# A change to a kernel

A Trainium2 kernel in Tile for eight cores. Each change is traced through the code before it is run; then its result is given, and at the end why.

## The inputs

From the reference program:

~~~python
kernel_name = 'mk_adj_resnorm_d2_adj_r2_ea862b'
~~~

The reference program's inputs, by name, type and shape, before any split over the cores:

~~~text
x: bfloat16 [4096, 256]
adj: bfloat16 [4096, 4096]
L0_gnn_W1: bfloat16 [256, 256]
L0_gnn_b1: bfloat16 [256]
L0_gnn_asrc1: bfloat16 [256]
L0_gnn_adst1: bfloat16 [256]
L0_gnn_W2: bfloat16 [256, 256]
L0_gnn_b2: bfloat16 [256]
L0_gnn_asrc2: bfloat16 [256]
L0_gnn_adst2: bfloat16 [256]
L1_gnn_wq0: bfloat16 [256, 256]
L1_gnn_bq0: bfloat16 [256]
L1_gnn_wk0: bfloat16 [256, 256]
L1_gnn_bk0: bfloat16 [256]
L1_gnn_wv0: bfloat16 [256, 256]
L1_gnn_bv0: bfloat16 [256]
L1_gnn_wres: bfloat16 [256, 256]
L1_gnn_bres: bfloat16 [256]
L1_gnn_wq1: bfloat16 [256, 256]
L1_gnn_bq1: bfloat16 [256]
L1_gnn_wk1: bfloat16 [256, 256]
L1_gnn_bk1: bfloat16 [256]
L1_gnn_wv1: bfloat16 [256, 256]
L1_gnn_bv1: bfloat16 [256]
~~~

## The kernel

This version passes the check below. Parts that the changes do not touch are left out, as marked.

~~~python
from contextlib import ExitStack
import concourse.bass as bass
import concourse.tile as tile
from concourse import mybir
BF = mybir.dt.bfloat16
F32 = mybir.dt.float32
ALU = mybir.AluOpType
ACTF = mybir.ActivationFunctionType
AX = mybir.AxisListType
GROUPS = [list(range(8))]
SAFE = 30.0
XW = 272
def input_shard_spec():
    return {"adj": (("core_a", "core_b", "hbm"), None)}
def kernel(tc, ins, outs):
    with ExitStack() as es:
        _body(tc, tc.nc, ins, outs[0], es)
def _weave(fg, bg, per):
    bg = iter(bg)
    for _ in fg:
        for _ in range(per):
            f = next(bg, None)
            if f is not None:
                f()
    for f in bg:
        f()
def _body(tc, nc, ins, out, es):
    V, S, G, T = nc.vector, nc.scalar, nc.gpsimd, nc.tensor
    keep = es.enter_context(tc.sbuf_pool(name="keep", bufs=1))
    work = es.enter_context(tc.sbuf_pool(name="work", bufs=2))
    ps_big = es.enter_context(tc.psum_pool(name="ps_big", bufs=2))
    ps_tp = es.enter_context(tc.psum_pool(name="ps_tp", bufs=2))
    ps_mi = es.enter_context(tc.psum_pool(name="ps_mi", bufs=2))
    def K(shape, dt, name):
        return keep.tile(shape, dt, name=name)
    def tp_tile():
        return ps_tp.tile([128, 1024], BF, name="tp")
    def mi_tile():
        return ps_mi.tile([128, 512], F32, name="mi")
    def big_tile():
        return ps_big.tile([128, 1024], F32, name="big")
    adjT = K([128, 4, 8, 512], BF, "adjT")
    h1a = [K([128, 8, XW], BF, f"h1a{r}") for r in range(4)]
    ident = K([128, 128], BF, "ident")
    ones = K([128, 128], BF, "ones")
    xown = K([128, 4, 256], BF, "xown")
# ... lines 47 to 53 stand in the diff
    pid = nc.sync.partition_id()
    G.memset(ident[:], 0.0)
    G.affine_select(out=ident[:], in_=ident[:], compare_op=ALU.not_equal, fill=1.0, base=0,
                    pattern=[[-1, 128]], channel_multiplier=1)
    G.memset(ones[:], 1.0)
    g_mask = ExitStack()
    gat = g_mask.enter_context(tc.sbuf_pool(name="gat", bufs=1))
    g_x = ExitStack()
    gx = g_x.enter_context(tc.sbuf_pool(name="gx", bufs=1))
    g_st = ExitStack()
    wst = es.enter_context(tc.sbuf_pool(name="wst", bufs=1, side="right"))
    early = g_st.enter_context(tc.sbuf_pool(name="early", bufs=1, side="right"))
    stage = g_st.enter_context(tc.sbuf_pool(name="stage", bufs=3, side="right"))
    defer1 = g_st.enter_context(tc.sbuf_pool(name="defer1", bufs=8, side="right"))
    mask = gat.tile([128, 4, 8, 512], BF, name="mask")
    h0a = [gx.tile([128, 8, XW], BF, name=f"h0a{r}") for r in range(4)]
# ... lines 70 to 80 stand in the diff
        nc.sync.dma_start(out=t[:], in_=ins[name][:].partition_broadcast(128))
        return t
    def load_wx(name):
        t = early.tile([128, 2, 258], BF, name="wx_" + name)
        nc.sync.dma_start(out=t[:, :, 0:256], in_=ins[name].rearrange("(c p) d -> p c d", p=128))
        return t
    def load_col(name):
        t = K([128, 2], BF, "c_" + name)
        nc.sync.dma_start(out=t[:], in_=ins[name].rearrange("(c p) -> p c", p=128), allow_slow_non_contiguous=True)
        return t
    nc.sync.dma_start(out=xown[:], in_=ins["x"][bass.ds(pid * 512, 512), :].rearrange("(r p) d -> p r d", p=128))
    W1 = load_wx("L0_gnn_W1")
    a1s, a1d, b1b = load_bc("L0_gnn_asrc1"), load_bc("L0_gnn_adst1"), load_bc("L0_gnn_b1")
    stages = []
    for R in range(8):
        st = stage.tile([128, 4, 512], BF, name="st")
        nc.sync.dma_start(out=st[:], in_=ins["adj"].rearrange("(r p) j -> p r j", p=128)[:, :, R * 512:(R + 1) * 512])
        stages.append(st)
        if R == 1:
            W2 = load_wx("L0_gnn_W2")
            a2s, a2d, b2b = load_bc("L0_gnn_asrc2"), load_bc("L0_gnn_adst2"), load_bc("L0_gnn_b2")
        if R == 0:
            adiag = early.tile([128, 4, 128], BF, name="adiag")
            for r in range(4):
                nc.sync.dma_start(out=adiag[:, r, :],
                                  in_=ins["adj"][r * 128:(r + 1) * 128, bass.ds(pid * 512 + r * 128, 128)])
    wq = [load_w(f"L1_gnn_wq{i}", wst) for i in range(2)]
    wk = [load_w(f"L1_gnn_wk{i}", wst) for i in range(2)]
# ... lines 109 to 116 stand in the diff
            for k, a in enumerate((a_s, a_d)):
                junk = work.tile([128, 256], F32, name="y4", bufs=4)
                V.scalar_tensor_tensor(out=junk[:], in0=Wm[:, c, 0:256], scalar=1.0, in1=a[:], op0=ALU.mult,
                                       op1=ALU.mult, accum_out=wc[:, c, k:k + 1])
        lo = K([128, 2, 2], BF, "wlo" + tag)
        V.tensor_copy(out=Wm[:, :, 256:258], in_=wc[:])
        V.tensor_tensor(out=lo[:], in0=wc[:], in1=Wm[:, :, 256:258], op=ALU.subtract)
        return lo
    def score_rows(Wm, lo, tag):
        wh = K([128, 2, 2], F32, "wh" + tag)
        wl = K([128, 2, 2], F32, "wl" + tag)
        V.tensor_copy(out=wh[:], in_=Wm[:, :, 256:258])
        V.tensor_copy(out=wl[:], in_=lo[:])
        rep = K([128, 2, 2, 128], BF, "wrep" + tag)
        for k in range(2):
            for c in range(2):
                S.activation(out=rep[:, k, c, :], in_=ones[:], func=ACTF.Copy, scale=(wh if k == 0 else wl)[:, c, 1:2])
        return rep
    def linear(Wm, lo, bb, xT, hs):
        ps = mi_tile()
        for c in range(2):
            T.matmul(ps[:, 0:258], xT[:, c, :], Wm[:, c, :], start=(c == 0), stop=False)
        for c in range(2):
            T.matmul(ps[:, 256:258], xT[:, c, :], lo[:, c, :], start=False, stop=(c == 1))
        V.tensor_tensor(out=hs[:, 0:256], in0=ps[:, 0:256], in1=bb[:], op=ALU.add)
        V.tensor_copy(out=scores_of(hs), in_=ps[:, 256:258])
    def scores_of(rows):
        return rows[..., 258:262].bitcast(F32)
    def tpose(src):
        tp = tp_tile()
        for c in range(2):
            T.transpose(tp[:, c * 128:(c + 1) * 128], src[:, c * 128:(c + 1) * 128], ident[:])
        return tp[:, 0:256].rearrange("p (c r) -> p c r", c=2)
    def ecopy(eng, out, in_):
        if eng is S:
            S.copy(out=out, in_=in_)
        else:
            eng.tensor_copy(out=out, in_=in_)
    def gather(cc, sem, dst, src):
        i32 = mybir.dt.int32
        inc = cc.remote_dma_broadcast_einops(dst.bitcast(i32), src.bitcast(i32), remote_sem=sem,
                                             repeat="R p f -> S p R f")
        cc.wait_inc(sem, inc, acquire=[dst])
    def flatT(t):
        return t.rearrange("p c i -> p (c i)")
    cc_stack = ExitStack()
    cc = cc_stack.enter_context(tc.collective(
        replica_groups=GROUPS, sems=8, shared_outs=[t[:] for t in h0a + h1a]))
    sems = list(cc.sems)
    def gat_g(xT4, rep, tag):
        ps = mi_tile()
        n = 0
        for c in range(2):
            for k in range(2):
                T.matmul(ps[:], rep[:, k, c, :], xT4[:, :, c, :], start=(n == 0), stop=(n == 3))
                n += 1
        Gt = gat.tile([128, 512], BF, name="G" + tag)
        S.activation(out=Gt[:], in_=ps[:], func=ACTF.Exp, scale=0.8)
        return Gt, ps
    def adj_block(b, eng=S):
        R, rr = b // 2, b % 2
        tp = tp_tile().rearrange("p (a i) -> p a i", a=2)
        for k in range(2):
            r = rr * 2 + k
            for rt in range(4):
                T.transpose(tp[:, k, rt * 128:(rt + 1) * 128], stages[R][:, rt, r * 128:(r + 1) * 128], ident[:])
        ecopy(eng, adjT[:, rr * 2:rr * 2 + 2, R, :], tp)
    def mask_block(b):
        R, rr = b // 2, b % 2
        V.tensor_scalar(out=mask[:, rr * 2:rr * 2 + 2, R, :], in0=adjT[:, rr * 2:rr * 2 + 2, R, :], scalar1=0.0,
                        scalar2=None, op0=ALU.not_equal)
    g_order = ExitStack()
    g_order.enter_context(tc.manual_schedule())
    G.memset(h0s[:, :, 256:XW], 1.0)
    xoT = early.tile([128, 4, 2, 128], BF, name="xoT")
# ... lines 192 to 207 stand in the diff
            junk = work.tile([128, 256], F32, name="y4", bufs=4)
            V.scalar_tensor_tensor(out=junk[:, 0:128], in0=adiag[:, r, :], scalar=1.0, in1=ident[:], op0=ALU.mult,
                                   op1=ALU.mult, accum_out=adj0[:, r:r + 1])
        V.tensor_scalar(out=adj0[:], in0=adj0[:], scalar1=0.0, scalar2=None, op0=ALU.is_equal)
    def gat_diag(sc, tag):
        ug = K([128, 3, 4], F32, "ug" + tag)
        S.activation(out=ug[:, 0, :], in_=sc[:, :, 0], func=ACTF.Exp)
        S.activation(out=ug[:, 1, :], in_=sc[:, :, 0], func=ACTF.Exp, scale=0.2)
        S.activation(out=ug[:, 2, :], in_=sc[:, :, 1], func=ACTF.Exp, scale=0.8)
        V.tensor_tensor(out=ug[:, 0, :], in0=ug[:, 0, :], in1=ug[:, 2, :], op=ALU.mult)
        V.tensor_tensor(out=ug[:, 0, :], in0=ug[:, 0, :], in1=ug[:, 1, :], op=ALU.max)
        V.tensor_tensor(out=ug[:, 0, :], in0=ug[:, 0, :], in1=adj0[:], op=ALU.mult)
        Dg = gat.tile([128, 4, 128], BF, name="Dg" + tag)
        for r in range(4):
            S.activation(out=Dg[:, r, :], in_=ident[:], func=ACTF.Copy, scale=ug[:, 0, r:r + 1])
        return Dg
    def key_factors(uv, gmx, ha, r):
        s = scores_of(ha[r])
        S.activation(out=uv[:, 0, r, :], in_=s[:, :, 0], func=ACTF.Exp)
        S.activation(out=uv[:, 1, r, :], in_=s[:, :, 0], func=ACTF.Exp, scale=0.2)
        S.mul(out=uv[:, 2, r, :], in_=s[:, :, 0], mul=0.8)
        S.mul(out=uv[:, 3, r, :], in_=s[:, :, 0], mul=0.2)
        V.tensor_reduce(out=gmx[:, r:r + 1], in_=s, axis=AX.XY, op=ALU.max, apply_absolute_value=True)
    def guard(maxes, tag):
        m = K([128, 1], F32, "gm" + tag)
        V.tensor_reduce(out=m[:], in_=maxes, axis=AX.X, op=ALU.max)
        ok = K([128, 1], BF, "gok" + tag)
        V.tensor_scalar(out=ok[:], in0=m[:], scalar1=SAFE, scalar2=None, op0=ALU.is_le)
# ... lines 236 to 243 stand in the diff
        nm = work.tile([128, 3, 4], F32, name="slow_m", bufs=1)
        V.tensor_copy(out=sd[:, 0, :], in_=sc[:, :, 1])
        V.tensor_scalar(out=sd[:, 1, :], in0=sc[:, :, 1], scalar1=0.2, scalar2=None, op0=ALU.mult)
        V.tensor_tensor(out=sd[:, 2, :], in0=sc[:, :, 0], in1=sc[:, :, 1], op=ALU.add)
        V.scalar_tensor_tensor(out=sd[:, 2, :], in0=sd[:, 2, :], scalar=0.2, in1=sd[:, 2, :], op0=ALU.mult, op1=ALU.max)
        V.tensor_scalar(out=nm[:, 0, :], in0=sd[:, 2, :], scalar1=-1.0, scalar2=None, op0=ALU.mult)
        def steps(use):
            with tc.For_i(0, 8) as R:
                bc = mi_tile()
                for r in range(4):
                    for q in range(2):
                        dg = work.tile([128, 128], BF, name="slow_d", bufs=2)
                        V.tensor_scalar(out=dg[:], in0=ident[:], scalar1=hl[q][:, r, bass.ds(R, 1)], scalar2=None,
                                        op0=ALU.mult)
                        T.matmul(bc[:, r * 128:(r + 1) * 128], ones[:], dg[:], start=(q == 0), stop=(q == 1))
                for rt in range(4):
                    S.activation(out=a[:], in_=bc[:], func=ACTF.Identity, bias=sd[:, 1, rt:rt + 1], scale=0.2)
                    V.scalar_tensor_tensor(out=a[:], in0=bc[:], scalar=sd[:, 0, rt:rt + 1], in1=a[:], op0=ALU.add,
                                           op1=ALU.max)
                    tp = tp_tile()
                    for r in range(4):
                        m = work.tile([128, 128], BF, name="slow_d", bufs=2)
                        V.tensor_copy(out=m[:], in_=mask[:, r, bass.ds(R, 1), rt * 128:(rt + 1) * 128]
                                      .rearrange("p a i -> p (a i)"))
                        T.transpose(tp[:, r * 128:(r + 1) * 128], m[:], ident[:])
                    pen = work.tile([128, 512], BF, name="E", bufs=6)
                    V.tensor_scalar(out=pen[:], in0=tp[:, 0:512], scalar1=-1.0, scalar2=1e30, op0=ALU.add, op1=ALU.mult)
                    V.tensor_tensor(out=a[:], in0=a[:], in1=pen[:], op=ALU.add)
                    use(R, rt)
        def row_max(R, rt):
            V.tensor_reduce(out=nm[:, 1, rt:rt + 1], in_=a[:], axis=AX.X, op=ALU.max, negate=True)
            V.tensor_tensor(out=nm[:, 0, rt:rt + 1], in0=nm[:, 0, rt:rt + 1], in1=nm[:, 1, rt:rt + 1], op=ALU.min)
        steps(row_max)
        V.tensor_tensor(out=nm[:, 2, :], in0=sd[:, 2, :], in1=nm[:, 0, :], op=ALU.add)
        S.activation(out=nm[:, 2, :], in_=nm[:, 2, :], func=ACTF.Exp)
        V.tensor_tensor(out=nm[:, 2, :], in0=nm[:, 2, :], in1=adj0[:], op=ALU.mult)
        for P in lateP:
            V.memset(P[:], 0.0)
        for rt in range(4):
            Zr = Z[rt // 2][:, rt % 2, 0:257]
# ... lines 284 to 288 left out
        def add_keys(R, rt):
            P = work.tile([128, 512], BF, name="E", bufs=6)
            S.activation(out=P[:], in_=a[:], func=ACTF.Exp, bias=nm[:, 0, rt:rt + 1], scale=1.0)
            tp = tp_tile()
            for r in range(4):
                T.transpose(tp[:, r * 128:(r + 1) * 128], P[:, r * 128:(r + 1) * 128], ident[:])
            PT = work.tile([128, 8, 128], BF, name="PT", bufs=3)
            V.tensor_copy(out=PT[:, 0:4, :], in_=tp[:, 0:512].rearrange("p (k i) -> p k i", k=4))
            for r in range(4):
                T.matmul(Z[rt // 2][:, rt % 2, 0:257], PT[:, r, :], x_of(r, R), start=False, stop=False)
        steps(add_keys)
        zero = work.tile([128, 128], BF, name="slow_d", bufs=2)
        V.memset(zero[:], 0.0)
        for rt in range(2 if lateP else 4):
            T.matmul(Z[rt // 2][:, rt % 2, 0:257], zero[:], x_own[:, rt, 0:257], start=False, stop=True)
    def edge_exp(Gt, sdb, uv, r, R, on_act):
        E = work.tile([128, 512], BF, name="E", bufs=6)
        col = [uv[:, k, r, R:R + 1] for k in range(4)]
        if on_act:
            t = work.tile([128, 512], F32, name="El", bufs=1)
            S.activation(out=t[:], in_=sdb[:], func=ACTF.Relu, bias=col[2], scale=0.8)
            S.activation(out=E[:], in_=t[:], func=ACTF.Exp, bias=col[3])
        else:
            V.tensor_scalar(out=E[:], in0=Gt[:], scalar1=col[0], scalar2=col[1], op0=ALU.mult, op1=ALU.max)
        return E
    def edge_mask(E, r, R, pool, on_pool):
        P = pool.tile([128, 512], BF, name="Pm")
        (G if on_pool else V).tensor_tensor(out=P[:], in0=E[:], in1=mask[:, r, R, :], op=ALU.mult)
        return P
    def edge_mm(Z, P, rts, x, first, last):
        for rt in rts:
            T.matmul(Z[rt // 2][:, rt % 2, 0:257], P[:, rt * 128:(rt + 1) * 128], x, start=first, stop=last)
    def z_tiles():
        return [big_tile().rearrange("p (a b) -> p a b", a=2) for _ in range(2)]
    def z_self(Z, Dg, xo):
        for r in range(4):
            T.matmul(Z[r // 2][:, r % 2, 0:257], Dg[:, r, :], xo[:, r, 0:257], start=False, stop=False)
    def gat_main(order, Z, Gt, sdb, uv, ha, pool, act_every, late_from, hooks):
# ... lines 327 to 332 stand in the diff
            first, last = n == 0, n == mms[-1]
            edge_mm(Z, P, range(4) if n < late_from else (0, 1), x, first, last)
# ... lines 335 to 341 stand in the diff
                f()
            if t < 32:
                r, R = order[t]
                Es[t] = edge_exp(Gt, sdb, uv, r, R, act_tile(t))
# ... lines 346 to 353 stand in the diff
        return late, lateP
    sc1, sc2 = scores_of(h0s), scores_of(h1s)
    uv1 = K([128, 4, 4, 8], F32, "uv1")
    gmx1 = K([128, 4], F32, "gmx1")
    Z = z_tiles()
    order1 = [(r, R) for r in range(4) for R in range(2)] + [(r, R) for R in range(2, 8) for r in range(4)]
# ... lines 360 to 378 stand in the diff
    def split_scores(src):
        hb = work.tile([128, 8], BF, name="slow_b", bufs=1)
        hl = [work.tile([128, 4, 8], F32, name=f"slow_h{q}", bufs=1) for q in range(2)]
        for r in range(4):
            V.tensor_copy(out=hb[:], in_=src(r))
            V.tensor_copy(out=hl[0][:, r, :], in_=hb[:])
            V.tensor_tensor(out=hl[1][:, r, :], in0=src(r), in1=hl[0][:, r, :], op=ALU.subtract)
        return hl
    with tc.If(bads["1"]):
        true_max_gat(Z, sc1, split_scores(lambda r: scores_of(h0a[r])[:, :, 0]), h0s,
# ... lines 389 to 425 stand in the diff
            A.append(At)
            for c in range(2):
                ps = mi_tile()
                for o in range(2):
                    T.matmul(ps[:, 0:256], wq[i][:, o, c * 128:(c + 1) * 128], wk[i][:, o, :], start=(o == 0),
                             stop=(o == 1))
                S.mul(out=At[:, c, :], in_=ps[:, 0:256], mul=1.0 / 16.0)
                yield
            q = K([128, 2], F32, f"qb{i}")
            qb.append(q)
            ps = mi_tile()
            for c in range(2):
                for o in range(2):
                    T.matmul(ps[:, c:c + 1], wk[i][:, o, c * 128:(c + 1) * 128], bqc[i][:, o:o + 1], start=(o == 0),
# ... lines 440 to 466 stand in the diff
    sems = list(cc.sems)
    g_d2 = ExitStack()
    defer2 = g_d2.enter_context(tc.sbuf_pool(name="defer2", bufs=19, reuse_waits="tile"))
    uv2 = K([128, 4, 4, 8], F32, "uv2")
    Z2 = z_tiles()
    gmx2 = K([128, 4], F32, "gmx2")
    steps = prep()
    hooks = {t: [] for t in range(40)}
    for r in range(4):
        hooks[8 * r].append(lambda r=r: key_factors(uv2, gmx2, h1a, r))
    Dg2 = []
    hooks[6].append(lambda: Dg2.append(gat_diag(sc2, "2")))
    hooks[12].append(lambda: z_self(Z2, Dg2[0], h1s))
# ... lines 480 to 486 stand in the diff
    with tc.If(bads["2"]):
        true_max_gat(Z2, sc2, split_scores(lambda r: scores_of(h1a[r])[:, :, 0]), h1s,
                     lambda r, R: h1a[r][:, bass.ds(R, 1), 0:257].rearrange("p a d -> p (a d)"), lateP2)
    def rstd(rs, mv, n):
        V.tensor_scalar(out=rs[:, 0, 0:n], in0=mv, scalar1=1e-5, scalar2=None, op0=ALU.add)
        G.tensor_tensor(out=rs[:, 1, 0:n], in0=rs[:, 0, 0:n], in1=epsc[:, 0:n], op=ALU.pow)
    def make_q(i, xTr, q):
        ps = mi_tile()
        for o in range(2):
            for c in range(2):
                T.matmul(ps[:, o * 128:(o + 1) * 128], A[i][:, c, o * 128:(o + 1) * 128], xTr[:, c, :],
# ... lines 498 to 563 stand in the diff
    def scores(i, rt, r):
        qT, xT, _ = LAYERS[i]
        if (i, rt) not in Ps:
            Ps[i, rt] = att.tile([128, 4, 1024], BF, name="P", bufs=4)
            stats[i, rt] = work.tile([128, 2, 4], F32, name="stat", bufs=4)
        P, st = Ps[i, rt], stats[i, rt]
        ps = big_tile()
        for h in range(2):
            for c in range(2):
                T.matmul(ps[:, h * 512:(h + 1) * 512], qT[:, rt, c, :], xT[r][:, h * 4:(h + 1) * 4, c, :],
                         start=(c == 0), stop=(c == 1))
# ... lines 575 to 585 stand in the diff
        V.reciprocal(out=nm[:, 6:7], in_=nm[:, 5:6])
# ... lines 587 to 593 stand in the diff
                                op1=ALU.mult)
    PTs = {}
    def turn(i, rt, r):
        tp = tp_tile()
        for R in range(8):
            T.transpose(tp[:, R * 128:(R + 1) * 128], Ps[i, rt][:, r, R * 128:(R + 1) * 128], ident[:])
        PT = work.tile([128, 8, 128], BF, name="PT", bufs=3)
        V.tensor_tensor(out=PT[:], in0=tp.rearrange("p (R i) -> p R i", R=8),
                        in1=adjT[:, r, :, rt * 128:(rt + 1) * 128], op=ALU.add)
        PTs[i, rt, r] = PT
    def mix(i, rt, r):
        xa = LAYERS[i][2]
        if r == 0:
# ... lines 607 to 694 stand in the diff
~~~

## The check

Each version is built for the chip and then run in the instruction-level simulator with its race detector on. The run must end, and the outputs must be finite and agree with the reference within bounds. A version can fail by a data race, a semaphore race, a deadlock, NaN or inf, wrong values, a read of memory that it has not written, or a refusal by the build. The simulator fills memory that was never written with NaN and refuses most reads of bytes that still belong to an earlier tile. Tile gives a tile its slot at its first write; tiles of one tag take their slots in the order in which the code first writes them, while other ready work may be reordered; a deadlock over slots is found when the kernel is built. The race detector takes semaphore waits and drains, with what follows from them, as order. Queue order serves between TensorE's matmuls and transposes, except in the row-tile case below; on another engine it does not order a compute instruction's write after an earlier compute instruction's read, whatever the distance. It also counts as data races, when nothing orders them, two engines on one PSUM bank and 32-partition quadrant, reads included; two matmuls from different row tiles of one tiling mode into one bank and quadrant; and two Pool instructions in which different Q7 cores both read or both write the same 16 partitions, the cores being counted from each operand's start partition. A wait on an engine's compute instruction covers its earlier compute instructions. Most reads of SBUF or PSUM bytes last written under another tensor's name are refused, padding included.

## Change 1, to the kernel above

~~~diff
--- before.py
+++ after.py
@@ -47,7 +47,6 @@
     h0s = K([128, 4, XW], BF, "h0s")
     x1f = K([128, 4, 256], F32, "x1f")
     h1s = K([128, 4, XW], BF, "h1s")
-    x1s = K([128, 4, XW], BF, "x1s")
     x1Ts = K([128, 4, 2, 128], BF, "x1Ts")
     epsc = K([128, 4], F32, "epsc")
     V.memset(epsc[:], -0.5)
@@ -70,11 +69,6 @@
     def load_w(name, pool=keep):
         t = pool.tile([128, 2, 256], BF, name="w_" + name)
         nc.sync.dma_start(out=t[:], in_=ins[name].rearrange("(c p) d -> p c d", p=128))
-        return t
-    def load_row(name):
-        t = K([128, 256], BF, "r_" + name)
-        G.memset(t[:], 0.0)
-        nc.sync.dma_start(out=t[0:1, :], in_=ins[name][:].unsqueeze(0))
         return t
     def load_bc(name):
         t = early.tile([128, 256], BF, name="bc_" + name)
@@ -109,8 +103,10 @@
     bqc = [load_col(f"L1_gnn_bq{i}") for i in range(2)]
     wv = [load_w(f"L1_gnn_wv{i}", wst) for i in range(2)]
     wres = load_w("L1_gnn_wres", wst)
-    bvr = [load_row(f"L1_gnn_bv{i}") for i in range(2)]
-    bresr = load_row("L1_gnn_bres")
+    brow = K([128, 3, 256], BF, "brow")
+    G.memset(brow[:], 0.0)
+    for k, name in enumerate(("L1_gnn_bv0", "L1_gnn_bres", "L1_gnn_bv1")):
+        nc.sync.dma_start(out=brow[0:1, k, :], in_=ins[name][:].unsqueeze(0))
     def score_vectors(Wm, a_s, a_d, tag):
         wc = K([128, 2, 2], F32, "wc" + tag)
         for c in range(2):
@@ -192,16 +188,14 @@
     for r in range(4):
         ecopy(S, xoT[:, r], tpose(xown[:, r, :]))
     lo1 = score_vectors(W1, a1s, a1d, "1")
-    adj_block(0)
+    rep1 = score_rows(W1, lo1, "1")
     for r in range(4):
         linear(W1, lo1, b1b, xoT[:, r], h0s[:, r, :])
         gather(cc, sems[r], h0a[r][:], h0s[:, r, :])
-    rep1 = score_rows(W1, lo1, "1")
     G1, _ = gat_g(xoT, rep1, "1")
-    for b in (1, 2):
+    for b in (0, 1, 2):
         adj_block(b)
-    for b in (0, 1, 2):
-        mask_block(b)
+    mask_block(0)
     adj0 = K([128, 4], F32, "adj0")
     def own_diagonal():
         for r in range(4):
@@ -236,8 +230,8 @@
         ps = mi_tile()
         T.matmul(ps[:, 0:1], ones[:], ok[:], start=True, stop=True)
         bad = K([128, 1], mybir.dt.int32, "gbad" + tag)
-        V.tensor_scalar(out=bad[:], in0=ps[:, 0:1], scalar1=127.5, scalar2=None, op0=ALU.is_lt)
-        return nc.values_load(bad[0:1, 0:1], min_val=0, max_val=1)
+        S.activation(out=bad[:], in_=ps[:, 0:1], func=ACTF.Copy, scale=-1.0, bias=128.0)
+        return bad
     def true_max_gat(Z, sc, hl, x_own, x_of, lateP):
         a = work.tile([128, 512], F32, name="El", bufs=1)
         sd = work.tile([128, 3, 4], F32, name="slow_s", bufs=1)
@@ -327,6 +321,8 @@
         late, lateP, Es, Ps = [], [], {}, {}
         def act_tile(n):
             return act_every and n % act_every == 2
+        def pool_tile(n):
+            return n < 29 and (act_tile(n) or n % 5 in ((0,) if act_every else (1, 3)))
         def mm(n):
             r, R = order[n]
             x, P = ha[r][:, R, 0:257], Ps.pop(n)
@@ -335,7 +331,7 @@
             if n >= late_from:
                 lateP.append(P)
                 late.append(lambda: edge_mm(Z, P, (2, 3), x, first, last))
-        mms = sorted(range(32), key=lambda n: n + (4.5 if act_tile(n) and n < 27 else 0))
+        mms = sorted(range(32), key=lambda n: n + (4.5 if act_tile(n) else 1.5 if pool_tile(n) else 0))
         todo = list(mms)
         for t in range(len(order) + 5):
             for f in hooks.get(t, ()):
@@ -346,8 +342,8 @@
             n = t - 1
             if 0 <= n < 32:
                 r, R = order[n]
-                Ps[n] = edge_mask(Es.pop(n), r, R, pool, act_tile(n) or n % 5 in (1, 3))
-            if t >= 4 and todo:
+                Ps[n] = edge_mask(Es.pop(n), r, R, pool, pool_tile(n))
+            if t >= 3 and todo and (t < 32 or todo[0] < 30):
                 mm(todo.pop(0))
         while todo:
             mm(todo.pop(0))
@@ -360,19 +356,24 @@
     bads = {}
     def set_bad(gmx, tag):
         bads[tag] = guard(gmx[:], tag)
+    def load_bad(tag):
+        bads[tag] = nc.values_load(bads[tag][0:1, 0:1], min_val=0, max_val=128)
     hooks = {t: [] for t in range(40)}
     for r in range(4):
         hooks[2 * r].append(lambda r=r: key_factors(uv1, gmx1, h0a, r))
     for b in range(3, 16):
         hooks[2 * b - 5].append(lambda b=b: adj_block(b))
         hooks[2 * b - 3].append(lambda b=b: mask_block(b))
+    hooks[1].insert(0, lambda: mask_block(2))
+    hooks[3].insert(0, lambda: mask_block(1))
     hooks[9].append(own_diagonal)
     Dg1, sv2 = [], []
     hooks[11].append(lambda: Dg1.append(gat_diag(sc1, "1")))
     hooks[16].append(lambda: z_self(Z, Dg1[0], h0s))
     hooks[18].append(lambda: set_bad(gmx1, "1"))
-    hooks[30].append(lambda: sv2.append(score_vectors(W2, a2s, a2d, "2")))
-    hooks[32].append(lambda: sv2.append(score_rows(W2, sv2[0], "2")))
+    hooks[30].append(lambda: load_bad("1"))
+    hooks[22].append(lambda: sv2.append(score_vectors(W2, a2s, a2d, "2")))
+    hooks[24].append(lambda: sv2.append(score_rows(W2, sv2[0], "2")))
     gat_main(order1, Z, G1, None, uv1, h0a, defer1, 0, 32, hooks)
     lo2, rep2 = sv2
     g_order.close()
@@ -389,37 +390,43 @@
                      lambda r, R: h0a[r][:, bass.ds(R, 1), 0:257].rearrange("p a d -> p (a d)"), [])
     h1T = K([128, 4, 2, 128], BF, "h1T")
     G.memset(h1s[:, :, 256:XW], 1.0)
-    def epilogue1(rts):
-        hs = []
-        for r in rts:
-            Zr = Z[r // 2][:, r % 2, :]
-            rl = work.tile([128, 1], F32, name="rl", bufs=4)
-            V.reciprocal(out=rl[:], in_=Zr[:, 256:257])
-            h = work.tile([128, 256], BF, name="Zn4", bufs=4)
-            S.activation(out=h[:], in_=Zr[:, 0:256], func=ACTF.Relu, scale=rl[:])
-            hs.append(h)
-        yield
-        for r, h in zip(rts, hs):
-            ecopy(V, h1T[:, r], tpose(h))
-        yield
-        for r in rts:
-            if r == 2:
-                G2s.extend(gat_g(h1T, rep2, "2"))
-                sdb2 = gat.tile([128, 512], F32, name="sdb2")
-                S.copy(out=sdb2[:], in_=G2s.pop())
-                G2s.append(sdb2)
+    def epilogue1():
+        rl = work.tile([128, 2, 2], F32, name="rl", bufs=2)
+        hs = [work.tile([128, 256], BF, name="Zn4", bufs=4) for _ in range(4)]
+        for b in range(2):
+            V.reciprocal(out=rl[:, b, :], in_=Z[b][:, :, 256])
+        def norm(r, eng):
+            Zr, q = Z[r // 2][:, r % 2, 0:256], rl[:, r // 2, r % 2:r % 2 + 1]
+            if eng is S:
+                S.activation(out=hs[r][:], in_=Zr, func=ACTF.Relu, scale=q)
+            else:
+                V.tensor_scalar(out=hs[r][:], in0=Zr, scalar1=q, scalar2=0.0, op0=ALU.mult, op1=ALU.max)
+        def send(r):
             linear(W2, lo2, b2b, h1T[:, r], h1s[:, r, :])
             gather(cc, sems[4 + r], h1a[r][:], h1s[:, r, :])
-            yield
-    A, qb, wvT, bvb = [], [], [], []
-    def transposed_w(w, name):
-        t = K([128, 2, 256], BF, name)
+        norm(0, S)
+        norm(2, V)
+        norm(1, S)
+        ecopy(V, h1T[:, 0], tpose(hs[0]))
+        norm(3, S)
+        ecopy(V, h1T[:, 2], tpose(hs[2]))
+        ecopy(V, h1T[:, 1], tpose(hs[1]))
+        send(0)
+        ecopy(V, h1T[:, 3], tpose(hs[3]))
+        G2, ps = gat_g(h1T, rep2, "2")
+        sdb2 = gat.tile([128, 512], F32, name="sdb2")
+        S.copy(out=sdb2[:], in_=ps[:])
+        for r in range(1, 4):
+            send(r)
+        return G2, sdb2
+    A, qb, bvb = [], [], []
+    wvT = [K([128, 2, 512], BF, "wvT0"), K([128, 2, 256], BF, "wvT1")]
+    def transposed_w(w, dst):
         tp = tp_tile()
         for ci in range(2):
             for co in range(2):
                 T.transpose(tp[:, (ci * 2 + co) * 128:(ci * 2 + co + 1) * 128], w[:, co, ci * 128:(ci + 1) * 128], ident[:])
-        S.copy(out=t[:], in_=tp[:, 0:512].rearrange("p (c o) -> p c o", c=2))
-        return t
+        S.copy(out=dst, in_=tp[:, 0:512].rearrange("p (c o) -> p c o", c=2))
     def prep():
         for i in range(2):
             At = K([128, 2, 256], BF, f"A{i}")
@@ -440,27 +447,25 @@
                              stop=(o == 1))
             S.mul(out=q[:], in_=ps[:, 0:2], mul=1.0 / 16.0)
             yield
-            b = K([128, 256], F32, f"bvb{i}")
+            n = 512 if i == 0 else 256
+            b = K([128, n], F32, f"bvb{i}")
             ps = mi_tile()
-            T.matmul(ps[:, 0:256], ones[:], bvr[i][:], start=True, stop=True)
-            S.copy(out=b[:], in_=ps[:, 0:256])
+            T.matmul(ps[:, 0:n], ones[:], brow[:].rearrange("p k d -> p (k d)")[:, i * 512:i * 512 + n], start=True, stop=True)
+            S.copy(out=b[:], in_=ps[:, 0:n])
             bvb.append(b)
             yield
-            wvT.append(transposed_w(wv[i], f"wvT{i}"))
+            transposed_w(wv[i], wvT[i][:, :, 0:256])
             yield
-        wvT.append(transposed_w(wres, "wresT"))
-        yield
-    G2s = []
+        transposed_w(wres, wvT[0][:, :, 256:512])
+        yield
     g_order = ExitStack()
     g_order.enter_context(tc.manual_schedule())
-    for _ in epilogue1(range(4)):
-        pass
-    G2, sdb2 = G2s
+    G2, sdb2 = epilogue1()
     cc_stack.close()
     g_st.close()
     g_x.close()
     x1p = es.enter_context(tc.sbuf_pool(name="x1p", bufs=1, side="right", reuse_waits="tile"))
-    x1a = [x1p.tile([128, 8, XW], BF, name=f"x1a{r}") for r in range(4)]
+    x1a = [x1p.tile([128, 8, 256], BF, name=f"x1a{r}") for r in range(4)]
     x1Ta = [x1p.tile([128, 8, 2, 128], BF, name=f"x1Ta{r}") for r in range(4)]
     cc = cc_stack.enter_context(tc.collective(
         replica_groups=GROUPS, sems=8, shared_outs=[t[:] for t in x1a + x1Ta]))
@@ -480,7 +485,8 @@
     for t in range(9, 25):
         hooks[t].append(lambda: next(steps, None))
     hooks[26].append(lambda: set_bad(gmx2, "2"))
-    late2, lateP2 = gat_main([(r, R) for r in range(4) for R in range(8)], Z2, G2, sdb2, uv2, h1a, defer2, 4, 16, hooks)
+    hooks[32].append(lambda: load_bad("2"))
+    late2, lateP2 = gat_main([(r, R) for r in range(4) for R in range(8)], Z2, G2, sdb2, uv2, h1a, defer2, 5, 16, hooks)
     for _ in steps:
         pass
     g_order.close()
@@ -498,66 +504,82 @@
                          start=(c == 0), stop=(c == 1))
             V.tensor_scalar(out=q[:, o, :], in0=ps[:, o * 128:(o + 1) * 128], scalar1=qb[i][:, o:o + 1],
                             scalar2=None, op0=ALU.add)
+    def mean_rstd(y, mv, k):
+        st = work.tile([128, 6], F32, name="bst", bufs=4)
+        V.bn_stats(out=st[:], in_=y)
+        V.bn_aggr(out=mv[:, k, :], in_=st[:])
+    g_order = ExitStack()
+    g_order.enter_context(tc.manual_schedule())
     qT0 = K([128, 4, 2, 128], BF, "qT0")
     res = K([128, 4, 256], F32, "res")
-    G.memset(x1s[:, :, 256:XW], 1.0)
-    def epilogue2(rts):
-        ys = []
+    v1s = h1s
+    x2Ts = x1Ts
+    def e2_rows(b):
+        rl = work.tile([128, 2, 2], F32, name="rl", bufs=2)
         mv = work.tile([128, 4, 2], F32, name="bmv")
-        for r in rts:
-            Zr = Z2[r // 2][:, r % 2, :]
-            rl = work.tile([128, 1], F32, name="rl", bufs=4)
-            V.reciprocal(out=rl[:], in_=Zr[:, 256:257])
-            y = work.tile([128, 256], F32, name="y4", bufs=4)
-            S.activation(out=y[:], in_=Zr[:, 0:256], func=ACTF.Relu, scale=rl[:])
-            ys.append(y)
-        yield
-        for r, y in zip(rts, ys):
-            V.tensor_tensor(out=y[:], in0=y[:], in1=xown[:, r, :], op=ALU.add)
-        for k, y in enumerate(ys):
-            st = work.tile([128, 6], F32, name="bst", bufs=4)
-            V.bn_stats(out=st[:], in_=y[:])
-            V.bn_aggr(out=mv[:, k, :], in_=st[:])
         rs = work.tile([128, 2, 4], F32, name="brs")
-        rstd(rs, mv[:, 0:len(rts), 1], len(rts))
-        yield
-        for k, r in enumerate(rts):
-            V.tensor_scalar(out=x1f[:, r, :], in0=ys[k][:], scalar1=mv[:, k, 0:1], scalar2=rs[:, 1, k:k + 1],
+        ys = [work.tile([128, 256], F32, name="y4", bufs=4) for _ in range(2)]
+        V.reciprocal(out=rl[:, 0, :], in_=Z2[b][:, :, 256])
+        S.activation(out=ys[0][:], in_=Z2[b][:, 0, 0:256], func=ACTF.Relu, scale=rl[:, 0, 0:1])
+        S.activation(out=ys[1][:], in_=Z2[b][:, 1, 0:256], func=ACTF.Relu, scale=rl[:, 0, 1:2])
+        yield
+        for k in range(2):
+            V.tensor_tensor(out=ys[k][:], in0=ys[k][:], in1=xown[:, b * 2 + k, :], op=ALU.add)
+            mean_rstd(ys[k][:], mv, k)
+        rstd(rs, mv[:, 0:2, 1], 2)
+        yield
+        xs = []
+        for k in range(2):
+            x = work.tile([128, 256], BF, name="Zn4", bufs=4)
+            V.tensor_scalar(out=x[:], in0=ys[k][:], scalar1=mv[:, k, 0:1], scalar2=rs[:, 1, k:k + 1], op0=ALU.subtract,
+                            op1=ALU.mult)
+            xs.append(x)
+        yield
+        for k in range(2):
+            r = b * 2 + k
+            ecopy(V, x1Ts[:, r], tpose(xs[k]))
+            gather(cc, sems[r], x1Ta[r].rearrange("p R c i -> p R (c i)"), flatT(x1Ts[:, r]))
+        for k in range(2):
+            V.tensor_scalar(out=x1f[:, b * 2 + k, :], in0=ys[k][:], scalar1=mv[:, k, 0:1], scalar2=rs[:, 1, k:k + 1],
                             op0=ALU.subtract, op1=ALU.mult)
-            S.copy(out=x1s[:, r, 0:256], in_=x1f[:, r, :])
-            yield
-        for r in rts:
-            ecopy(V, x1Ts[:, r], tpose(x1s[:, r, :]))
-            gather(cc, sems[r], x1Ta[r].rearrange("p R c i -> p R (c i)"), flatT(x1Ts[:, r]))
-            yield
-        for r in rts:
+        yield
+        for k in range(2):
+            r = b * 2 + k
             make_q(0, x1Ts[:, r], qT0[:, r])
             yield
-        for r in rts:
-            gather(cc, sems[4 + r], x1a[r][:], x1s[:, r, :])
+        for k in range(2):
+            r = b * 2 + k
             ps = mi_tile()
-            T.matmul(ps[:, 0:256], ones[:], bresr[:], start=True, stop=False)
             for c in range(2):
-                T.matmul(ps[:, 0:256], x1Ts[:, r, c, :], wvT[2][:, c, :], start=False, stop=(c == 1))
-            S.copy(out=res[:, r, :], in_=ps[:, 0:256])
+                T.matmul(ps[:], x1Ts[:, r, c, :], wvT[0][:, c, :], start=(c == 0), stop=(c == 1))
+            V.tensor_tensor(out=v1s[:, r, 0:256], in0=ps[:, 0:256], in1=bvb[0][:, 0:256], op=ALU.add)
+            V.tensor_tensor(out=res[:, r, :], in0=ps[:, 256:512], in1=bvb[0][:, 256:512], op=ALU.add)
+            gather(cc, sems[4 + r], x1a[r][:], v1s[:, r, 0:256])
             yield
-    _weave(epilogue2((0, 1)), late2, 1)
-    fin2 = epilogue2((2, 3))
-    for _ in fin2:
-        pass
+    e01, e23 = e2_rows(0), e2_rows(1)
+    def run(gen, n):
+        for _ in range(n):
+            next(gen, None)
+    run(e01, 3)
+    for f in late2:
+        f()
+    run(e23, 1)
+    run(e01, 1)
+    run(e23, 1)
+    run(e01, 2)
+    run(e23, 2)
+    run(e01, 2)
+    run(e23, 4)
     cc_stack.close()
     g_d2.close()
     g_mask.close()
     att = es.enter_context(tc.sbuf_pool(name="att", bufs=1, reuse_waits="tile"))
-    x2a = h1a
+    x2a = [t[:, :, 0:256] for t in h1a]
     x2Ta = [att.tile([128, 8, 2, 128], BF, name=f"x2Ta{r}") for r in range(4)]
-    x2s = att.tile([128, 4, XW], BF, name="x2s")
     x2f = att.tile([128, 4, 256], F32, name="x2f")
-    x2Ts = att.tile([128, 4, 2, 128], BF, name="x2Ts")
-    qT1, outs_s = h1T, xown
-    G.memset(x2s[:, :, 256:XW], 1.0)
+    qT1, outs_s, v2s = h1T, xown, h0s
     cc = cc_stack.enter_context(tc.collective(
-        replica_groups=GROUPS, sems=8, shared_outs=[t[:] for t in x2a + x2Ta]))
+        replica_groups=GROUPS, sems=8, shared_outs=[t[:] for t in h1a + x2Ta]))
     sems = list(cc.sems)
     LAYERS = ((qT0, x1Ta, x1a), (qT1, x2Ta, x2a))
     Ps, stats, Zps = {}, {}, {}
@@ -575,11 +597,14 @@
         V.tensor_reduce(out=st[:, 0, r:r + 1], in_=ps[:], axis=AX.X, op=ALU.max, negate=True)
         S.activation(out=P[:, r, :], in_=ps[:], func=ACTF.Exp, bias=st[:, 0, r:r + 1], scale=1.0,
                      accum_out=st[:, 1, r:r + 1])
-    def normalise(i, rt):
-        P, st = Ps[i, rt], stats[i, rt]
-        nm = work.tile([128, 8], F32, name="nm", bufs=4)
+    nms = {}
+    def row_max(i, rt):
+        st = stats[i, rt]
+        nm = nms[i, rt] = work.tile([128, 8], F32, name="nm", bufs=4)
         V.tensor_reduce(out=nm[:, 0:1], in_=st[:, 0, :], axis=AX.X, op=ALU.min)
         S.activation(out=nm[:, 1:5], in_=st[:, 0, :], func=ACTF.Exp, bias=nm[:, 0:1], scale=-1.0)
+    def normalise(i, rt):
+        P, st, nm = Ps[i, rt], stats[i, rt], nms[i, rt]
         junk = work.tile([128, 4], F32, name="junk4")
         V.scalar_tensor_tensor(out=junk[:], in0=nm[:, 1:5], scalar=1.0, in1=st[:, 1, :], op0=ALU.mult, op1=ALU.mult,
                                accum_out=nm[:, 5:6])
@@ -587,7 +612,7 @@
         f = work.tile([128, 4], F32, name="fac", bufs=4)
         V.tensor_scalar(out=f[:], in0=nm[:, 1:5], scalar1=nm[:, 6:7], scalar2=None, op0=ALU.mult)
         for r in range(4):
-            if r == 0:
+            if rt == 0 or r == 0:
                 V.tensor_scalar(out=P[:, r, :], in0=P[:, r, :], scalar1=f[:, r:r + 1], scalar2=None, op0=ALU.mult)
             else:
                 G.tensor_scalar(out=P[:, r, :], in0=P[:, r, :], scalar1=f[:, r:r + 1], scalar2=1.0, op0=ALU.mult,
@@ -607,88 +632,93 @@
             Zps[i, rt] = mi_tile()
         PT = PTs.pop((i, rt, r))
         for R in range(8):
-            T.matmul(Zps[i, rt][:, 0:257], PT[:, R, :], xa[r][:, R, 0:257], start=(r == 0 and R == 0),
+            T.matmul(Zps[i, rt][:, 0:256], PT[:, R, :], xa[r][:, R, 0:256], start=(r == 0 and R == 0),
                      stop=(r == 3 and R == 7))
-    def finish(i, rt):
-        Zp = Zps.pop((i, rt))
-        Zn = work.tile([128, 256], BF, name="Zn4", bufs=4)
-        S.copy(out=Zn[:], in_=Zp[:, 0:256])
-        cnt = work.tile([128, 1], F32, name="cnt")
-        V.tensor_copy(out=cnt[:], in_=Zp[:, 256:257])
-        yield
-        ZT = work.tile([128, 2, 128], BF, name="ZT4", bufs=4)
-        ecopy(S, ZT[:], tpose(Zn))
+    def finish0(rt):
+        Zp = Zps.pop((0, rt))
+        V.scalar_tensor_tensor(out=x2f[:, rt, :], in0=Zp[:, 0:256], scalar=0.0, in1=res[:, rt, :], op0=ALU.max,
+                               op1=ALU.add)
+        x = work.tile([128, 256], BF, name="Zn4", bufs=4)
+        S.copy(out=x[:], in_=x2f[:, rt, :])
+        yield
+        ecopy(V, x2Ts[:, rt], tpose(x))
+        gather(cc, sems[rt], x2Ta[rt].rearrange("p R c i -> p R (c i)"), flatT(x2Ts[:, rt]))
+        yield
+        make_q(1, x2Ts[:, rt], qT1[:, rt])
         yield
         ps = mi_tile()
         for c in range(2):
-            T.matmul(ps[:, 0:256], ZT[:, c, :], wvT[i][:, c, :], start=(c == 0), stop=(c == 1))
-        y = work.tile([128, 256], F32, name="y4", bufs=4)
-        V.scalar_tensor_tensor(out=y[:], in0=bvb[i][:], scalar=cnt[:], in1=ps[:, 0:256], op0=ALU.mult, op1=ALU.add)
-        if i == 0:
-            V.scalar_tensor_tensor(out=x2f[:, rt, :], in0=y[:], scalar=0.0, in1=res[:, rt, :], op0=ALU.max, op1=ALU.add)
-            S.copy(out=x2s[:, rt, 0:256], in_=x2f[:, rt, :])
-            yield
-            ecopy(S, x2Ts[:, rt], tpose(x2s[:, rt, :]))
-            gather(cc, sems[rt], x2Ta[rt].rearrange("p R c i -> p R (c i)"), flatT(x2Ts[:, rt]))
-            gather(cc, sems[4 + rt], x2a[rt][:], x2s[:, rt, :])
-            yield
-            make_q(1, x2Ts[:, rt], qT1[:, rt])
-            V.tensor_tensor(out=x2f[:, rt, :], in0=x2f[:, rt, :], in1=x1f[:, rt, :], op=ALU.add)
-            yield
-        else:
-            x3 = work.tile([128, 256], F32, name="y4", bufs=4)
-            V.scalar_tensor_tensor(out=x3[:], in0=y[:], scalar=0.0, in1=x2f[:, rt, :], op0=ALU.max, op1=ALU.add)
-            st = work.tile([128, 6], F32, name="bst", bufs=4)
-            mv = work.tile([128, 2], F32, name="bmv1")
-            V.bn_stats(out=st[:], in_=x3[:])
-            V.bn_aggr(out=mv[:], in_=st[:])
-            rs = work.tile([128, 2, 4], F32, name="brs")
-            rstd(rs, mv[:, 1:2], 1)
-            V.tensor_scalar(out=outs_s[:, rt, :], in0=x3[:], scalar1=mv[:, 0:1], scalar2=rs[:, 1, 0:1],
-                            op0=ALU.subtract, op1=ALU.mult)
-            yield
-            inc = cc.remote_dma_broadcast_einops(x1a[rt][:, :, 0:256], outs_s[:, rt, :], remote_sem=sems[rt],
-                                                 repeat="R p f -> S p R f")
-            cc.wait_inc(sems[rt], inc, acquire=[x1a[rt][:]])
-            nc.sync.dma_start(out=out.rearrange("(R r p) d -> r p R d", r=4, p=128)[rt], in_=x1a[rt][:, :, 0:256])
-            yield
-    for i in range(2):
-        if i == 1:
-            cc_stack.close()
-            cc = cc_stack.enter_context(tc.collective(
-                replica_groups=GROUPS, sems=4, shared_outs=[t[:] for t in x1a]))
-            sems = list(cc.sems)
-        if i == 0:
-            order = [(0, 0), (0, 1), (1, 0), (1, 1), (0, 2), (1, 2), (0, 3), (1, 3)]
-        else:
-            order = [(0, 0), (0, 1), (0, 2), (1, 0), (1, 1), (1, 2), (2, 0), (2, 1), (2, 2), (0, 3), (1, 3), (2, 3)]
-        order += [(rt, r) for rt in range(4) for r in range(4) if (rt, r) not in order]
-        done = 0
-        first = 8 if i == 0 else 10
-        def emit_s():
-            nonlocal done
-            if done < 16:
-                rt, r = order[done]
-                scores(i, rt, r)
-                done += 1
-                if all((rt, q) in order[:done] for q in range(4)):
-                    normalise(i, rt)
-        for _ in range(first):
-            emit_s()
-        fins = []
-        def step():
-            if fins and next(fins[0], 0) == 0:
-                fins.pop(0)
-        for u in range(17):
-            emit_s()
-            if u < 16:
-                turn(i, u // 4, u % 4)
+            T.matmul(ps[:, 0:256], x2Ts[:, rt, c, :], wvT[1][:, c, :], start=(c == 0), stop=(c == 1))
+        V.tensor_tensor(out=v2s[:, rt, 0:256], in0=ps[:, 0:256], in1=bvb[1][:], op=ALU.add)
+        gather(cc, sems[4 + rt], x2a[rt], v2s[:, rt, 0:256])
+        G.tensor_tensor(out=x2f[:, rt, :], in0=x2f[:, rt, :], in1=x1f[:, rt, :], op=ALU.add)
+        yield
+    def finish1(rt):
+        Zp = Zps.pop((1, rt))
+        x3 = work.tile([128, 256], F32, name="y4", bufs=4)
+        V.scalar_tensor_tensor(out=x3[:], in0=Zp[:, 0:256], scalar=0.0, in1=x2f[:, rt, :], op0=ALU.max, op1=ALU.add)
+        mv = work.tile([128, 4, 2], F32, name="bmv")
+        rs = work.tile([128, 2, 4], F32, name="brs")
+        mean_rstd(x3[:], mv, 0)
+        rstd(rs, mv[:, 0:1, 1], 1)
+        yield
+        V.tensor_scalar(out=outs_s[:, rt, :], in0=x3[:], scalar1=mv[:, 0, 0:1], scalar2=rs[:, 1, 0:1],
+                        op0=ALU.subtract, op1=ALU.mult)
+        gather(cc, sems[rt], x1a[rt][:], outs_s[:, rt, :])
+        nc.sync.dma_start(out=out.rearrange("(R r p) d -> r p R d", r=4, p=128)[rt], in_=x1a[rt][:])
+        yield
+    units = [[(0, 0), (1, 0), (0, 1), (1, 1), (0, 2), (0, 3), (1, 2), (1, 3)]
+             + [(rt, r) for rt in (2, 3) for r in range(4)],
+             [(0, 0), (0, 1), (1, 0), (1, 1), (2, 0), (2, 1), (0, 2), (1, 2), (2, 2), (3, 0), (0, 3), (3, 1), (1, 3),
+              (3, 2), (2, 3), (3, 3)]]
+    pend, seen, fins = [], [], []
+    def emit_s(i):
+        if not units[i]:
+            return
+        rt, r = units[i].pop(0)
+        scores(i, rt, r)
+        for f in pend:
+            f()
+        pend.clear()
+        seen.append((i, rt))
+        if seen.count((i, rt)) == 4:
+            row_max(i, rt)
+            pend.append(lambda: normalise(i, rt))
+    def step():
+        while fins and next(fins[0], 0) == 0:
+            fins.pop(0)
+    def slot(i, u, n):
+        for k in n:
+            emit_s(k)
+        if not n:
+            for f in pend:
+                f()
+            pend.clear()
+        if u < 16:
+            turn(i, u // 4, u % 4)
+            step()
+        if u > 0:
+            mix(i, (u - 1) // 4, (u - 1) % 4)
+            if u % 4 == 0:
+                fins.append((finish0, finish1)[i](u // 4 - 1))
                 step()
-            if u > 0:
-                mix(i, (u - 1) // 4, (u - 1) % 4)
-                if u % 4 == 0:
-                    fins.append(finish(i, u // 4 - 1))
-                step()
-        while fins:
-            step()
+    for _ in range(8):
+        emit_s(0)
+    ahead = {8: [1], 12: [1], 13: [1], 14: [1], 15: [1]}
+    for u in range(17):
+        slot(0, u, [0] if u < 8 else ahead.get(u, []))
+    for _ in range(8):
+        emit_s(1)
+        step()
+    while fins:
+        step()
     cc_stack.close()
+    cc = cc_stack.enter_context(tc.collective(
+        replica_groups=GROUPS, sems=4, shared_outs=[t[:] for t in x1a]))
+    sems = list(cc.sems)
+    for u in range(17):
+        slot(1, u, [1] if units[1] else [])
+    while fins:
+        step()
+    g_order.close()
+    cc_stack.close()
~~~

### Trace

1. The diff in order.
 - `x1s`, `load_row` and the `bvr`/`bresr` rows go; `brow` [128,3,256] holds bv0, bres and bv1.
 - `rep1` moves before the `linear` loop; block 0 is transposed later; masks 1 and 2 move to hooks 3 and 1.
 - `guard` ends in a ScalarE Copy to int32; `values_load` moves to `load_bad`, max 128.
 - `gat_main`: new `pool_tile`, a new `mms` sort key, matmuls from t=3, and a tail condition.
 - `epilogue1` becomes one function; `rl` is [128,2,2].
 - `wvT` becomes two preallocated tiles; `x1a` becomes 256 wide.
 - The second GAT takes `act_every` 5 where it was 4, with `late_from` 16.
 - `e2_rows` replaces `epilogue2`; values are projected before mixing; `h1s`, `x1Ts` and `h0s` are reused.
 - `row_max`/`normalise` split; `finish0`/`finish1`; `units`, `slot`, and layer 1 scores issued early.

2. `brow`. Flattened, bv0 is at 0:256, bres at 256:512, bv1 at 512:768. The matmul takes `i * 512:i * 512 + n`, so i=0 reads 0:512 and i=1 reads 512:768. `G.memset(brow[:], 0.0)` covers all partitions and the DMAs fill row 0, so `ones` broadcasts each row. 512 fp32 is one bank. This closes.

3. Masks in the first GAT. Order n=0..7 is (0,0),(0,1),(1,0),(1,1),(2,0),... and block b holds R=b//2 with r pair b%2. Tile n is masked at t=n+1. n=1 needs block 2 at t=2, and hook 1 makes it. n=4 needs block 1 at t=5, and hook 3 makes it. n=5 needs block 3 at t=6, made at hook 3. This closes.

4. `guard`. A sum of 128 gives 128−128=0; a lower sum gives a positive integer up to 128, matching `max_val=128`. ScalarE may read PSUM, and the int32 goes to SBUF. `load_bad` at 30 follows `set_bad` at 18; in the second GAT it is 32 after 26. Both precede their `tc.If`. This closes.

5. `mms` in the first GAT, `act_every`=0. `act_tile` is 0 for every n; `pool_tile` holds for n%5 in (1,3), n<29. Keys are 0, 2.5, 2, 4.5, 4, ..., so the order is 0,2,1,4,3,5,7,6,... Position p is issued at t=p+3, when tiles up to p+2 exist. At the end todo[0] is 30 at t=33, so the trailing `while` drains it. `first` is `n == 0`, and tile 0 is indeed first. This closes.

6. `mms` in the second GAT, `act_every`=5. Does tile 0 still go first? `act_tile(0)` is `0 % 5 == 2`, false. `pool_tile(0)` is `0 < 29 and (False or 0 in (0,))`, true. Its key is 0+1.5=1.5. Tile 1 is neither kind, key 1. Tile 2 is an act tile, key 6.5. Tile 3 has key 3. The sorted order begins 1, 0, 3, 4, ...

7. What flags go with it? The unchanged line is `first, last = n == 0, n == mms[-1]`, and `edge_mm` passes `start=first`. At t=3 the first matmul into `Z2` is `mm(1)`, with `start=False` for all four `rt`, since 1 < 16. At t=4 `mm(0)` runs with `start=True` on the same four banks. The passing kernel's key only moved n%4==2, so tile 0 stayed in front there.

8. Is anything earlier able to start the group? `z_self(Z2, ...)` is at hook 12 and also uses `start=False`. `z_tiles()` writes nothing, and the other printed hooks before t=3 do not touch `Z2`. No start precedes `mm(1)`.

9. What does `mm(1)` meet in PSUM? `ps_big` has two slots of tag `big`. The two `Z` tiles held both and were read by `epilogue1`; the two `Z2` tiles take the same slots at their first write. The matmuls into `Z` left `has_written` set on columns 0:257 of each bank. The Trainium skill's PSUM page states that a matmul without `first_mm` adds where the bit is set, and that engine reads or writes do not clear the bit. So `mm(1)` adds onto `Z`'s sums, which is a read of bytes still belonging to an earlier tile. The check refuses such a read.

10. If accumulation were not treated as a refused read, `mm(0)` with `start=True` clears each bank's bits and overwrites. Tile 1, order (0,1), 128 of 4096 keys, vanishes from both numerator and column 256. The result is finite, a softmax over the other keys, off by an amount that depends on unprinted input data. It could be small after averaging.

11. Group end. Tile 27 has key 31.5 and 31 has key 31, so `mms[-1]` is 27 and `stop` goes there, last also in `late`. `defer2` has 19 slots: 16 late tiles stay, and the early ones are consumed around t=19. This closes.

12. `e2_rows` slots. `y4` has 4 buffers for 2+2 rows, `Zn4` 4 for 2+2, and `bmv`, `brs`, `rl` 2 each for two generators. e01 reaches its `x1f` writes before any fifth `y4`. `late2` runs before `run(e23, 1)` reads `Z2[1]`. This closes.

13. Reused names. `v1s = h1s` is rewritten only after `z_self` and the closed first collective. `x2Ts = x1Ts` and `v2s = h0s` are rewritten after the second collective closes. Columns 0:256 are written before each gather, and mixing reads only 0:256. Whether `acquire=[dst]` over a slice of `h1a` suffices is builder behaviour not printed; no finding rests on it.

14. Layer 1 scores ahead. `finish0(0)` runs stages at u=4..7 and `emit_s(1)` for (0,0) comes at u=8, after the gather and `make_q`. (0,1) at u=12 follows gather 1 at u=9. (2,0) at u=15 follows `make_q` of row 2 at u=14. The eight trailing calls start with (2,1); (3,0) comes fifth, after `finish0(3)` is through. `P` has 4 slots; (1,0) needs P(0,0), last turned at u=3, and (1,3) needs P(0,3), last turned at u=15. `normalise` runs before each `turn`: row 1 of layer 0 at slot 0, row 3 at u=8. This closes.

15. Weighing. The one certain fault is step 6: `pool_tile(0)` pushes the tile that carries `start=True` behind tile 1. It occurs in code order on TensorE, independent of schedule. The first consequence is `mm(1)` accumulating onto the earlier `Z` tile's data in the shared slot; the later one is a lost key tile, which would appear as wrong values, or within bounds if the averaging hides it. The forecast is a refused read of another tile's data, with wrong values second.

Verdict before the run: it reads memory that it has not written, or goes out of bounds (chance of passing: 13 in 100).

### Result

The version read memory that it had not written, or went out of bounds.

~~~text
concourse.bass_interp.WorkerFailure: Worker process crashed during simulation: 2 (exit code 1), 4 (exit code 1), 5 (exit code 1), 6 (exit code 1), 7 (exit code 1)
Worker 2 raised RuntimeError: Attempt to read data for psum tensor big_1249 (id: 52) accessed memory that's potentially conflicting with
- big_335 (line 41, id: 13)
(The other workers' errors are in this exception's `r
~~~

## Trying a fix

Steps 6 to 9 found it: `mm(1)` opens `Z2` with `start=False`. `big_1249` is likely a `Z2` tile over `big_335`, a `big` tile likely of `Z`; line 41 belongs to `big_335`. The message is cut. The start flag must follow `mms[0]`, as stop follows `mms[-1]`.

~~~diff
--- before.py
+++ after.py
@@ -327,5 +327,5 @@
             r, R = order[n]
             x, P = ha[r][:, R, 0:257], Ps.pop(n)
-            first, last = n == 0, n == mms[-1]
+            first, last = n == mms[0], n == mms[-1]
             edge_mm(Z, P, range(4) if n < late_from else (0, 1), x, first, last)
             if n >= late_from:
~~~

The second GAT now starts all four banks with `mm(1)`, and `mm(0)` adds to them; tile 1 lies below `late_from`, so no bank misses its start. In the first GAT `mms[0]` is 0, so nothing moves there. Slots, order and instruction counts stay as they were. The remaining risk is a later fault, in the reused `h1s`, `x1Ts` or `h0s` or the layer 1 scores, that the early stop hid. Chance of passing: 86 in 100.

The patched version passed the check.

The run confirms that giving the start to the tile really issued first ends the refused read; the later reuses and slot counts passed too. The patched version was not run on a chip. The patch cures the fault and gives up nothing: the sort key, issue order and pool split stay.

## Why change 1 failed

The rule is the one on the Trainium skill's PSUM page: a matmul without `first_mm` adds where the written bit is set, and `first_mm` clears the bits and overwrites, so the start belongs to the matmul issued first.

Before the change the same `first` line held, because the key moved only tiles with n%4==2 and tile 0 stayed in front.

A chip would be harmed: `mm(0)` would discard tile 1's 128 of 4096 keys. How far the outputs would move is not run.

The trace in hindsight. The forecast was right. Steps 6 and 7 decided it, and they hold. Recounted and confirmed: the order 1, 0, 3, 4; tile 27 last at key 31.5 against 31 for tile 31; the last early tile, 15, at position 16 and so t=19; (3,0) fifth among the trailing calls.

Step 13 left the partial `acquire=[dst]` over `h1a` open. The patched version, which differs only in the `first` line, passed, so the check accepts that, and what steps 11, 12 and 14 closed too. Step 10's size of error remains not run.

To carry over. When a change alters the order in which accumulating matmuls are issued, recompute which one comes first in each bank for each caller's arguments, and check that the start flag goes with that one.
